# A change to a kernel

A Trainium2 kernel in Tile. Each change is traced through the code before it is run; then its result is given, and at the end why.

## The inputs

From the reference program:

~~~python
kernel_name = 'mk_xattn_seq_d1_seqx_r2_879c67'
_drawn_inputs = setup_inputs
def setup_inputs(seed: int=0):
    np.random.seed(seed)
    _w = jnp.asarray
    def _rec_inputs():
        import jax
        import jax.numpy as jnp
        _rk = jax.random.key(seed)
        x = 7.22e-05 + 1 * jax.random.normal(jax.random.fold_in(_rk, 1), (32, 256, 1024), jnp.float32)
        _lenS = 256 - jax.random.randint(jax.random.fold_in(_rk, 7), (32,), 0, max(1, 256 // 4) + 1, jnp.int32)
        _lenS2 = 256 - jax.random.randint(jax.random.fold_in(_rk, 8), (32,), 0, max(1, 256 // 4) + 1, jnp.int32)
        _ctx_2048P = jax.random.normal(jax.random.fold_in(_rk, 11), (32, 16, 1024), jnp.float32)
        _ctx_2048c = jax.random.dirichlet(jax.random.fold_in(_rk, 511), 0.3 * jnp.ones((16,), jnp.float32), (32, 256))
        _ctx_2048t = jnp.einsum('bsk,bkd->bsd', _ctx_2048c, _ctx_2048P)
        _ctx_2048t = _ctx_2048t * jax.lax.rsqrt(jnp.mean(jnp.square(_ctx_2048t)) + 1e-12) * 0.953939
        ctx_2048 = 4.13588e-05 + 0.999923 * (_ctx_2048t + 0.3 * jax.random.normal(jax.random.fold_in(_rk, 611), (32, 256, 1024), jnp.float32))
        return (x, ctx_2048)
    x, ctx_2048 = _rec_inputs()
    def _L0_xattn_setup():
        import jax, jax.numpy as jnp
        import numpy as np
        B, C, N = (8, 256, 1024)
        key = jax.random.key(seed)
        ks = jax.random.split(key, 7)
        s = 1.0 / np.sqrt(C)
        return {'x': jax.random.normal(ks[0], (B, C, N), dtype=jnp.float32), 'y': jax.random.normal(ks[1], (B, C, N), dtype=jnp.float32), 'w_qk': jax.random.normal(ks[2], (C, C), dtype=jnp.float32) * s, 'w_v': jax.random.normal(ks[3], (C, C), dtype=jnp.float32) * s, 'b_v': jax.random.normal(ks[4], (C,), dtype=jnp.float32) * s, 'w_t': jax.random.normal(ks[5], (C, C), dtype=jnp.float32) * s, 'b_t': jax.random.normal(ks[6], (C,), dtype=jnp.float32) * s}
    _L0_xattn_all = _L0_xattn_setup()
    _L0_xattn_in = {k: v for k, v in _L0_xattn_all.items() if k in ('w_qk', 'w_v', 'b_v', 'w_t', 'b_t')}
    del _L0_xattn_all
    return {'x': x, 'ctx_2048': ctx_2048, 'L0_xattn_w_qk': _L0_xattn_in['w_qk'], 'L0_xattn_w_v': _L0_xattn_in['w_v'], 'L0_xattn_b_v': _L0_xattn_in['b_v'], 'L0_xattn_w_t': _L0_xattn_in['w_t'], 'L0_xattn_b_t': _L0_xattn_in['b_t']}
def setup_inputs(seed=0):
    import zlib
    import numpy as np
    out = dict(_drawn_inputs(seed))
    spreads = {}
    factors = {}
    for name, (base, spread) in spreads.items():
        noise = np.random.default_rng([zlib.crc32(name.encode()), seed]).standard_normal(out[name].shape)
        drawn = base * np.exp(spread * noise) if base else spread * noise
        out[name] = jnp.asarray(drawn.astype(out[name].dtype))
    for name, factor in factors.items():
        out[name] = (out[name] * factor).astype(out[name].dtype)
    return out
~~~

## The kernel

This version passes the check below. Parts that the changes do not touch are left out, as marked.

~~~python
from contextlib import ExitStack, nullcontext
import concourse.bass as bass
import concourse.tile as tile
from concourse import mybir
from concourse.bass import ts
from concourse.masks import make_identity
from concourse._compat import with_exitstack
F32 = mybir.dt.float32
F32R = mybir.dt.float32r
AF = mybir.ActivationFunctionType
ALU = mybir.AluOpType
AX = mybir.AxisListType
class Plan:
    SEEN = 0.06
    class Op:
        pass
    def __init__(self):
        self.ops, self.writer, self.readers = [], {}, {}
    def add(self, engine, busy, lag, reads, writes, trace, port=0.0, early=0.0):
        op = Plan.Op()
        op.at, op.engine, op.busy, op.lag, op.port, op.trace = len(self.ops), engine, busy, lag, port, trace
        op.early = early
        op.needs = {}
        def need(other):
            if other is not None and other is not op and not (other.engine == engine == "pe"):
# ... lines 26 to 31 stand in the diff
                need(other)
        for r in reads:
            self.readers.setdefault(r, []).append(op)
        for w in writes:
            self.writer[w] = op
            self.readers[w] = []
        self.ops.append(op)
    def order(self):
        ops = self.ops
        behind, before, last = {}, {}, None
        for op in ops:
            op.feeds = []
        for op in ops:
            for other in op.needs.values():
                other.feeds.append(op)
            if op.engine == "pe":
                if last is not None:
                    behind[last.at], before[op.at] = op, last
                last = op
        for op in reversed(ops):
            due = [f.due - op.busy - op.lag - self.SEEN for f in op.feeds]
            if op.at in behind:
                due.append(behind[op.at].due - op.busy)
            op.due = min(due, default=0.0) - op.early
        left = [len(op.needs) + (op.at in before) for op in ops]
        can = [0.0] * len(ops)
        free, ready, held, out = {}, {}, 0.0, []
        for op in ops:
            free.setdefault(op.engine, 0.0)
            if not left[op.at]:
                ready.setdefault(op.engine, []).append(op)
        while len(out) < len(ops):
            start, engine = min(
                (max(free[e], min(can[op.at] for op in some)), e) for e, some in ready.items() if some
            )
            within = start + self.LOOK
            op = min((o for o in ready[engine] if can[o.at] <= within), key=lambda o: (o.due, o.at))
            ready[engine].remove(op)
            t = max(free[engine], can[op.at])
            busy, done = op.busy, op.busy + op.lag
            if engine == "dve" and op.port and held > t:
                done = held - t + op.port
                busy, held = done, t + done
                free["pool"] = max(free["pool"], held)
            if engine == "pool" and op.port:
                held = t + op.port
            op.start = t
            free[engine] = t + busy
            out.append(op)
            nexts = [(f, t + done + self.SEEN) for f in op.feeds]
            if op.at in behind:
                nexts.append((behind[op.at], t + busy))
            for f, when in nexts:
                can[f.at] = max(can[f.at], when)
                left[f.at] -= 1
                if not left[f.at]:
                    ready.setdefault(f.engine, []).append(f)
        self.span = max(op.start + op.busy + op.lag for op in ops)
        return out
    def emit(self):
        best = None
        for look in (0.0, 0.15, 0.3):
            self.LOOK = look
            out = self.order()
            if best is None or self.span < best[0]:
                best = self.span, out
        self.span, out = best
# ... lines 99 to 114 stand in the diff
    ctx: ExitStack,
    tc: tile.TileContext,
    x: bass.AP,
    y: bass.AP,
    w_qk: bass.AP,
    w_v: bass.AP,
    b_v: bass.AP,
    w_t: bass.AP,
    b_t: bass.AP,
    out: bass.AP,
):
    nc = tc.nc
    B, C, N = x.shape
    P = 128
    KC = C // P
    NT = N // P
    MB = 512
    MH = N // MB
    HT = NT // 2
    EPS = 1e-7
    G32 = 32
    NG = P // G32
    NB = N // G32
    UP = 4096.0
    FORMS = 3
# ... lines 140 to 146 stand in the diff
    class InOrder:
        def __init__(self, engine):
            self.engine = engine
            self.last = None
        def __getattr__(self, name):
            def call(*args, **kwargs):
                behind = nullcontext() if self.last is None else tc.issue_after(self.last.ins)
                with behind:
                    self.last = getattr(self.engine, name)(*args, **kwargs)
# ... lines 156 to 158 left out
    plan = Plan()
    def on_pe(count, columns, reads, writes, trace):
        plan.add("pe", count * max(columns / 2400 + 1 / 75, 1 / 9), 0.163, reads, writes, trace)
    def on_act(columns, reads, writes, trace, more=0.0):
        plan.add("act", columns / 1200 + 0.1 + more, 0.09, reads, writes, trace)
    def on_dve(columns, reads, writes, trace):
        plan.add("dve", columns / 960 + 0.16, 0.0, reads, writes, trace)
    def dve_in_sbuf(columns, reads, writes, trace):
        busy = columns / 960 + 0.07
        plan.add("dve", busy, 0.0, reads, writes, trace, port=busy)
    def dve_small(busy, reads, writes, trace):
        plan.add("dve", busy, 0.0, reads, writes, trace)
    def on_pool(columns, reads, writes, trace):
        busy = columns * 2.25 / 1024 + 0.12
        plan.add("pool", busy, 0.0, reads, writes, trace, port=busy)
    def by_sync(landing, reads, writes, trace):
        plan.add("sync", 0.4, landing, reads, writes, trace)
    def by_act(landing, reads, writes, trace):
        plan.add("act", 0.4, landing, reads, writes, trace)
    def by_pool(landing, reads, writes, trace):
        plan.add("pool", 1.2, landing, reads, writes, trace)
    def value(v):
        return v.bitcast(F32)
    def flat(p):
        return p.rearrange("p h m -> p (h m)")
    def accumulate(into, from_):
        pool.dma_start(into, from_, accum_op=ALU.add)
    few = const.tile([P, P], F32, name="few")
    parts = const.tile([P, NB, NG + 1], F32, name="parts")
    sc = const.tile([P, NB, 1], F32, name="sc")
    ubias = const.tile([P, KC, 1], F32, name="ubias")
    xbias = const.tile([P, KC, 1], F32, name="xbias")
    gw, vw, tw = (const.tile([P, FORMS, KC, C], F32R, name=name) for name in ("gw", "vw", "tw"))
    xf = one.tile([P, FORMS, KC, N], F32R, name="xf")
    gf = one.tile([P, FORMS, KC, N], F32R, name="gf")
    uf = [one.tile([P, FORMS, HT * C], F32R, name=f"uf{q}") for q in range(MH)]
# ... lines 195 to 201 stand in the diff
    acc = one.tile([P, N], F32, name="acc")
    rc = one.tile([P, N], F32, name="rc")
    small = one.tile([P, 3, NT, 1], F32, name="small")
    wtb = one.tile([P, KC], F32, name="wtb")
    nbias = one.tile([P, KC, 1], F32, name="nbias")
    banks = ps_m.tile([P, 8, MB], F32, name="banks")
    def pair(j):
        return banks[:, 2 * j : 2 * j + 2]
    def in_pair(j):
        return [f"bank{2 * j}", f"bank{2 * j + 1}"]
    def matmul(into, lhs, rhs, start, stop):
        pe.matmul(into, lhs, rhs, start=start, stop=stop, skip_group_check=True)
    turn = [0, 1]
    def next_pair():
        j = turn.pop(0)
        turn.append(j)
        return j
# ... lines 219 to 237 stand in the diff
                N, [name[LOW], name[REST]], [name[LOW]],
                lambda: pool.tensor_tensor(f[:, LOW], value(f[:, LOW]), value(f[:, REST]), ALU.add),
# ... lines 240 to 246 stand in the diff
        return [f"xf{j}{k}{h}" for h in halves]
    def load_x(b):
# ... lines 249 to 255 stand in the diff
                    lambda: pool.tensor_tensor(xf[:, REST, k], xr[:, k], value(xf[:, HIGH, k]), ALU.subtract),
                )
                on_act(
                    N, x_names(HIGH, k), x_names(LOW, k),
# ... lines 260 to 266 stand in the diff
    def channels(j_pair, w, w_name, i, first=True, j_order=ORDER):
        both = pair(j_pair)
        for h in range(MH):
            for j in j_order:
                def of(h=h, j=j):
                    for k in range(KC):
                        matmul(
                            both[:, h], w[:, j, k, ts(i, P)], xf[:, j, k, ts(h, MB)],
                            first and j == j_order[0] and k == 0, j == j_order[-1] and k == KC - 1,
                        )
                on_pe(
                    KC, MB, [f"{w_name}{j}{k}" for k in range(KC)] + [f"xf{j}{k}{h}" for k in range(KC)],
                    [in_pair(j_pair)[h]], of,
                )
    def right(j_pair, forms, names):
        p, at = flat(pair(j_pair)), in_pair(j_pair)
        on_act(N, at, names[0], lambda: act.mul(forms[0], p, 1.0 / UP))
        on_dve(
            N, at + names[0], names[1],
            lambda: dve.scalar_tensor_tensor(forms[1], value(forms[0]), -UP, p, ALU.mult, ALU.add),
        )
        on_dve(
            N, at + names[1], names[2],
            lambda: dve.scalar_tensor_tensor(forms[2], p, 1.0 / UP, value(forms[1]), ALU.mult, ALU.subtract),
        )
    def key_forms(j_pair, i):
        right(j_pair, [gf[:, j, i] for j in range(FORMS)], [[f"gf{j}{i}"] for j in range(FORMS)])
    def keys(b, i):
        j = next_pair()
        channels(j, gw, "gw", i)
        key_forms(j, i)
    def values(b, q, j_pair):
        p = pair(j_pair)
        for t in range(HT):
            for j in ORDER:
                def of(t=t, j=j):
                    for k in range(KC):
                        matmul(
                            p[:, t // 2, ts(t % 2, C)], xf[:, j, k, ts(q * HT + t, P)], vw[:, j, k],
                            t % 2 == 0 and j == ORDER[0] and k == 0, j == ORDER[-1] and k == KC - 1,
                        )
                on_pe(
                    KC, C, [f"vw{j}"] + [f"xf{j}{k}{q}" for k in range(KC)], [in_pair(j_pair)[t // 2]], of
                )
        right(j_pair, [uf[q][:, j] for j in range(FORMS)], [[f"uf{q}{j}"] for j in range(FORMS)])
    def straight(b, c, j_pair):
        channels(j_pair, tw, "tw", c)
        p = flat(pair(j_pair))
        on_act(
            N, in_pair(j_pair) + ["bias"], [f"xe{c}"],
            lambda: act.activation(xe[:, c], p, AF.Identity, bias=xbias[:, c], scale=1.0),
        )
    def energy(b, n):
        jp = next_pair()
        s, e = (b * MH + n // HT) % NY, n % NE
        both, at, f = pair(jp), in_pair(jp), ef[n % NE]
        for h in range(MH):
            for j in ORDER:
                def of(h=h, j=j):
                    for k in range(KC):
                        matmul(
                            both[:, h], yf[s][:, j, k, ts(n % HT, P)], gf[:, j, k, ts(h, MB)],
                            j == ORDER[0] and k == 0, j == ORDER[-1] and k == KC - 1,
                        )
                on_pe(KC, MB, [f"yf{s}{j}"] + [f"gf{j}{k}" for k in range(KC)], [at[h]], of)
# ... lines 332 to 361 stand in the diff
        if len(channels_) == 1:
# ... lines 363 to 369 stand in the diff
                ),
# ... lines 371 to 377 stand in the diff
        )
        s = sc[:, :, 0]
        def moved(out_, in_):
            dve.tensor_reduce(out_, in_.unsqueeze(2), AX.X, ALU.add)
        def small_ops():
            for a in range(1, NG):
                moved(parts[:G32, :, a], parts[ts(a, G32), :, 0])
            dve.tensor_reduce(s[:G32], parts[:G32], AX.X, ALU.add)
# ... lines 386 to 388 left out
        dve_small(1.4, ["parts"], ["sc", "parts"], small_ops)
        dve_small(
            1.25, ["sc"], ["rc"],
            lambda: dve.transpose(rc.rearrange("p (j r) -> p j r", r=G32), sc.to_broadcast([P, NB, G32])),
        )
    def finish(b):
        for c in range(KC):
            def of(c=c):
                p = flat(pair(2 + c))
                on_dve(
                    N, in_pair(2 + c) + ["rc", "bias"], [f"z{c}"],
                    lambda: dve.scalar_tensor_tensor(z[:, c], p, ubias[:, c], rc, ALU.add, ALU.mult),
                )
                on_pool(
                    N, [f"z{c}", f"xe{c}"], [f"z{c}"],
# ... lines 404 to 410 stand in the diff
                )
                by_sync(2.6, [f"z{c}"], [f"stored{c}"], lambda: sync.dma_start(out[b, ts(c, P)], z[:, c]))
            of()
# ... lines 414 to 424 stand in the diff
            def of(c=c, h=h):
                p = pair(2 + c)[:, h]
                on_dve(
# ... lines 428 to 433 stand in the diff
        for h in range(MH):
            cuts = [(0, MB)] if (c, h) != (KC - 1, MH - 1) else [(0, MB // 2), (MB // 2, MB)]
            for lo, hi in cuts:
                for j in ORDER:
                    def of(h=h, j=j, lo=lo, hi=hi):
                        for k in range(KC):
                            matmul(
                                p[:, h, lo:hi], tw[:, j, k, ts(c, P)], xf[:, j, k, h * MB + lo : h * MB + hi],
                                False, j == ORDER[-1] and k == KC - 1,
                            )
                    on_pe(
                        KC, hi - lo, [f"tw{j}{k}" for k in range(KC)] + [f"xf{j}{k}{h}" for k in range(KC)],
                        [in_pair(2 + c)[h]], of,
                    )
                def piece(h=h, lo=lo, hi=hi):
                    at = slice(h * MB + lo, h * MB + hi)
                    on_dve(
                        hi - lo, [in_pair(2 + c)[h], f"xo{c}", "bias", f"stored{c}"], [f"z{c}{h}{lo}"],
                        lambda: dve.scalar_tensor_tensor(
                            z[:, c, at], p[:, h, lo:hi], nbias[:, c], xo[:, c, at], ALU.max, ALU.add
                        ),
                    )
                    by_sync(
                        2.1, [f"z{c}{h}{lo}"], [],
                        lambda: sync.dma_start(out[b, ts(c, P), at], z[:, c, at]),
                    )
                piece()
    stage = z.rearrange("p k n -> p (k n)")
    work = xe.rearrange("p k n -> p (k n)")
    def two(j):
        return stage[:, 2 * j * C : 2 * (j + 1) * C].rearrange("p (k c) -> p k c", k=KC)
    wqk, wv, wt = two(0), two(1), two(2)
    ident = two(3)[:, 0, :P]
    bt = two(3)[:, 0, P : P + KC].rearrange("p (k o) -> p k o", o=1)
    bv = two(3)[:, 1]
    wtT = acc[:, : KC * C]
    IN_Z = ["z0", "z1"]
    for k, (by, dma) in enumerate(((by_sync, sync), (by_act, act))):
        by(2.9, [], [f"wqk{k}"], lambda k=k, dma=dma: dma.dma_start(wqk[:, k], w_qk[ts(k, P)]))
    for h in range(MH):
        for k, (by, dma) in enumerate(((by_sync, sync), (by_act, act))):
            by(
                3.9 + h, [], [f"xr{k}{h}"],
                lambda k=k, h=h, dma=dma: dma.dma_start(xr[:, k, ts(h, MB)], x[0, ts(k, P), ts(h, MB)]),
            )
    by_sync(6.0, [], ["wt"], lambda: sync.dma_start(wt, w_t.rearrange("(k p) c -> p k c", p=P)))
    by_act(6.0, [], ["wv"], lambda: act.dma_start(wv, w_v.rearrange("(k p) c -> p k c", p=P)))
    plan.add("dve", 0.2, 0.0, [], ["few"], lambda: dve.memset(few, 0.0))
    plan.add("dve", 0.2, 0.0, [], ["parts"], lambda: dve.memset(parts[:, :, NG], EPS))
    plan.add("pool", 0.6, 0.0, [], ["ident"], lambda: make_identity(nc, ident))
    def fp32_on_pe(count, columns, reads, writes, trace):
        plan.add("pe", count * (columns * 4 / 2400 - 0.08), 0.163, reads, writes, trace)
    fp32_on_pe(
        5, P, ["few"], ["bank7"],
        lambda: [pe.matmul(banks[:, 7, :P], few, few, start=True, stop=True) for _ in range(5)],
    )
    def square(bank, left, right, reads, writes):
        for i in range(KC):
# ... lines 492 to 522 stand in the diff
    def first_x(h):
        at = ts(h, MB)
        for k in range(KC):
            def of(k=k):
                high, low, rest = (xf[:, j, k, at] for j in range(FORMS))
                raw, (nh, nl, nr) = xr[:, k, at], (x_names(j, k, (h,)) for j in range(FORMS))
                on_act(MB, [f"xr{k}{h}"], nh, lambda: act.copy(high, raw))
                add = dve_in_sbuf if k == 0 else on_pool
                on = dve if k == 0 else pool
                add(
                    MB, [f"xr{k}{h}"] + nh, nr,
                    lambda: on.tensor_tensor(rest, raw, value(high), ALU.subtract),
                )
                dve_in_sbuf(
                    MB, nh + nr, nl,
                    lambda: dve.scalar_tensor_tensor(
                        low, value(high), 1.0 / UP, value(rest), ALU.mult, ALU.add
                    ),
                )
            of()
    done = {}
    def first_keys(j, k, h):
        done[h] = done.get(h, 0) + 1
        start, stop = done[h] == 1, done[h] == FORMS * KC
        def of():
            for i in range(KC):
                matmul(pair(i)[:, h], gw[:, j, k, ts(i, P)], xf[:, j, k, ts(h, MB)], start, stop)
        on_pe(KC, MB, [f"gw{j}{k}", f"xf{j}{k}{h}"], [f"bank{2 * i + h}" for i in range(KC)], of)
        if all(done.get(g) == FORMS * KC for g in range(MH)):
            for i in range(KC):
                key_forms(i, i)
    def turned():
# ... lines 555 to 582 stand in the diff
        product = work[:, N + KC * C :].rearrange("p (k c) -> p k c", k=KC)
        def of():
            dve.tensor_tensor(product, wt, bv.unsqueeze(1).to_broadcast([P, KC, C]), ALU.mult)
            dve.tensor_reduce(wtb, product, AX.X, ALU.add)
            dve.tensor_scalar(ubias[:, :, 0], wtb, EPS, None, ALU.mult)
            dve.tensor_tensor(xbias[:, :, 0], bt[:, :, 0], wtb, ALU.subtract)
            dve.tensor_scalar(nbias[:, :, 0], xbias[:, :, 0], -1.0, None, ALU.mult)
        plan.add("dve", 2.0, 0.0, ["wt", "bv", "bt", "z1", "xe1"], ["bias"], of)
# ... lines 591 to 597 stand in the diff
            value_weights()
        elif token == "b":
            biases()
        elif token[0] == "x":
            first_x(int(token[1]))
        elif token[0] == "f":
            first_keys("HLR".index(token[1]), int(token[2]), int(token[3]))
        elif token == "y":
# ... lines 606 to 608 left out
    def high_pair():
        j = upper.pop(0)
        upper.append(j)
        return j
    def do(b, token):
        kind, free = token[0], token.endswith("^")
        n = int(token[1]) if len(token) > 1 else 0
        more = b + 1 < B
        if kind == "E":
            energy(b, n)
        elif kind == "A":
            attention(b, n)
        elif kind == "a":
            attention(b, NT - 1, (n,))
        elif kind == "V":
            values(b, n, high_pair() if free else next_pair())
        elif kind == "W":
            straight(b, n, high_pair() if free else next_pair())
        elif kind == "S":
            sums(b)
        elif kind == "O":
            finish(b)
        elif kind == "R":
# ... lines 632 to 637 stand in the diff
            if 2 * b + n < MH * B:
                load_y(2 * b + n)
        elif kind == "X":
            load_x(b + 1)
        elif kind == "k":
            keys(b + 1, n)
        elif kind == "v":
            values(b + 1, n, next_pair())
        else:
            raise ValueError(token)
    for token in SET_UP.split():
        set_up(token)
    for b in range(B):
        for token in (FIRST if b == 0 else LAST if b == B - 1 else STEADY).split():
            do(b, token)
    plan.emit()
_INS = [
    "x", "ctx_2048", "L0_xattn_w_qk", "L0_xattn_w_v", "L0_xattn_b_v", "L0_xattn_w_t", "L0_xattn_b_t",
]
_OUTS = [((32, 256, 1024), "float32")]
def kernel(**inputs):
    import numpy as _np
    import concourse.bacc as _bacc
# ... lines 661 to 665 left out
    for name in _INS:
        a = _np.ascontiguousarray(inputs[name])
        arrays[f"in_{name}_dram"] = a
        args.append(nc.dram_tensor(f"in_{name}_dram", a.shape, _mybir.dt.from_np(a.dtype), kind="ExternalInput").ap())
    for i, (shape, dtype) in enumerate(_OUTS):
        dt = _mybir.dt.from_np(_np.dtype(dtype))
        args.append(nc.dram_tensor(f"out_{i}_dram", shape, dt, kind="ExternalOutput").ap())
# ... lines 673 to 677 left out
~~~

## The check

Each version is built for the chip and then run in the instruction-level simulator with its race detector on. The run must end, and the outputs must be finite and agree with the reference within bounds. A version can fail by a data race, a semaphore race, a deadlock, NaN or inf, wrong values, a read of memory that it has not written, or a refusal by the build. The simulator fills memory that was never written with NaN and refuses most reads of bytes that still belong to an earlier tile. Tile gives a tile its slot at its first write; tiles of one tag take their slots in the order in which the code first writes them, while other ready work may be reordered; a deadlock over slots is found when the kernel is built.

## Change 1, to the kernel above

~~~diff
--- before.py
+++ after.py
@@ -26,6 +26,10 @@
                 op.needs[other.at] = other
         for r in reads:
             need(self.writer.get(r))
+            if r.startswith("bank"):
+                for other in self.readers.get(r, ()):
+                    if other.engine != engine:
+                        need(other)
         for w in writes:
             need(self.writer.get(w))
             for other in self.readers.get(w, ()):
@@ -99,16 +103,16 @@
         for op in out:
             op.trace()
 SET_UP = (
-    "G x0 x1 fH00 fH10 fH01 fH11 T fR00 fR10 fR01 fR11 Q fL00 fL10 fL01 fL11 y b"
+    "x1 G fH11 x0 T fL11 fH01 fR00 fH10 fL01 fR10 Q fR11 fH00 b fL10 y fL00 fR01"
 )
 FIRST = (
-    "V0 V1^ E0 E1 W0^ W1^ E2 X A0 E3 A1 E4 A2 E5 A3 E6 A4 E7 A5 Y2 A6 k1 S Y3 A7 k0 v0 O"
+    "V1^ V0 W0^ E0 E1 W1^ E2 A0 E3 A1 A2 E4 E5 A3 E6 A4 E7 Y2 A5 S X A6 k0 A7 O k1 v0 Y3"
 )
 STEADY = (
-    "V1^ E0 E1 W0^ W1^ E2 X A0 E3 A1 E4 A2 E5 A3 E6 A4 E7 A5 Y2 A6 k1 S Y3 A7 k0 v0 O"
+    "W1^ E0 E1 V1^ W0^ X E2 A0 E3 A1 A2 E4 E5 A3 E6 A4 E7 A5 A6 S k1 A7 k0 Y2 Y3 v0 O"
 )
 LAST = (
-    "V1^ E0 E1 E2 A0 E3 A1 E4 A2 E5 A3 E6 A4 R E7 A5 A6 S a0 a1 D0 D1 F0 F1"
+    "E0 E1 V1^ E2 A0 E3 A1 E4 A2 A3 E5 E6 A4 E7 A5 S A6 a0 a1 W0 D1 R F1 G0"
 )
 @with_exitstack
 def kernel_body(
@@ -140,7 +144,7 @@
     HIGH, LOW, REST = range(FORMS)
     ORDER = (HIGH, REST, LOW)
     NY = 2
-    NE = 3
+    NE = 4
     const = ctx.enter_context(tc.tile_pool(name="const", bufs=1))
     ps_m = ctx.enter_context(tc.tile_pool(name="ps_m", bufs=1, space=bass.MemoryType.PSUM))
     one = ctx.enter_context(tc.tile_pool(name="one", bufs=1))
@@ -195,7 +199,7 @@
     yf = [one.tile([P, FORMS, KC, MB], F32R, name=f"yf{i}") for i in range(NY)]
     ef = [one.tile([P, FORMS, N], F32R, name=f"ef{i}") for i in range(NE)]
     xr = one.tile([P, KC, N], F32, name="xr")
-    yr = [one.tile([P, KC, MB], F32, name=f"yr{i}") for i in range(NY)]
+    yr = one.tile([P, KC, MB], F32, name="yr")
     xo = one.tile([P, KC, N], F32, name="xo")
     xe = one.tile([P, KC, N], F32, name="xe")
     z = one.tile([P, KC, N], F32, name="z")
@@ -219,19 +223,19 @@
     def load_y(q, direct=False):
         b, half = divmod(q, MH)
         s = q % NY
-        f, r = yf[s], yr[s]
+        f, r = yf[s], yr
         name = {j: f"yf{s}{j}" for j in ORDER}
         from_ = y[b].rearrange("(k p) n -> p k n", p=P)[:, :, ts(half, MB)]
-        by_sync(4.3, [], [f"yr{s}"], lambda: sync.dma_start(r, from_))
-        on_act(N, [f"yr{s}"], [name[HIGH]], lambda: act.copy(f[:, HIGH], r))
+        by_sync(7.0, [], ["yr"], lambda: sync.dma_start(r, from_))
+        on_act(N, ["yr"], [name[HIGH]], lambda: act.copy(f[:, HIGH], r))
         if direct:
             on_pool(
-                N, [f"yr{s}", name[HIGH]], [name[REST]],
+                N, ["yr", name[HIGH]], [name[REST]],
                 lambda: pool.tensor_tensor(f[:, REST], r, value(f[:, HIGH]), ALU.subtract),
             )
         else:
             on_act(N, [name[HIGH]], [name[REST]], lambda: act.mul(f[:, REST], value(f[:, HIGH]), -1.0))
-            by_pool(5.2, [name[REST]], [name[REST]], lambda: accumulate(f[:, REST], from_))
+            by_pool(9.0, [name[REST]], [name[REST]], lambda: accumulate(f[:, REST], from_))
         on_act(N, [name[HIGH]], [name[LOW]], lambda: act.mul(f[:, LOW], value(f[:, HIGH]), 1.0 / UP))
         if direct:
             on_pool(
@@ -240,7 +244,7 @@
             )
         else:
             by_pool(
-                4.0, [name[LOW], name[REST]], [name[LOW]],
+                8.0, [name[LOW], name[REST]], [name[LOW]],
                 lambda: accumulate(value(f[:, LOW]), value(f[:, REST])),
             )
     def x_names(j, k, halves=range(MH)):
@@ -249,7 +253,7 @@
         for k in range(KC):
             def of(k=k):
                 raw = [f"xr{k}{h}" for h in range(MH)]
-                by_sync(3.1, [], raw, lambda: sync.dma_start(xr[:, k], x[b, ts(k, P)]))
+                by_sync(6.0, [], raw, lambda: sync.dma_start(xr[:, k], x[b, ts(k, P)]))
                 on_act(N, raw, x_names(HIGH, k), lambda: act.copy(xf[:, HIGH, k], xr[:, k]))
                 on_pool(
                     N, raw + x_names(HIGH, k), x_names(REST, k),
@@ -260,7 +264,7 @@
                     lambda: act.mul(xf[:, LOW, k], value(xf[:, HIGH, k]), 1.0 / UP),
                 )
                 by_pool(
-                    5.0, x_names(LOW, k) + x_names(REST, k), x_names(LOW, k),
+                    9.0, x_names(LOW, k) + x_names(REST, k), x_names(LOW, k),
                     lambda: accumulate(value(xf[:, LOW, k]), value(xf[:, REST, k])),
                 )
             of()
@@ -332,30 +336,37 @@
         p = flat(both)
         low, rs, ri = (small[:, i, n] for i in range(3))
         nm = {i: f"small{i}{n}" for i in range(3)}
-        he, le, re = (f"ef{e}{j}" for j in (HIGH, LOW, REST))
+        names = {j: [f"ef{e}{j}{h}" for h in range(MH)] for j in ORDER}
         on_dve(N, at, [nm[0]], lambda: dve.tensor_reduce(low, p, AX.X, ALU.min))
         on_act(
             N, at + [nm[0]], at + [nm[1]],
             lambda: act.activation(p, p, AF.Exp, bias=low, scale=-1.0, accum_out=rs), more=0.193,
         )
         dve_small(0.18, [nm[1]], [nm[2]], lambda: dve.reciprocal(ri, rs))
-        on_act(N, at + [nm[2]], [he], lambda: act.mul(f[:, HIGH], p, ri))
-        on_dve(
-            N, at + [nm[2], he], [re],
-            lambda: dve.scalar_tensor_tensor(f[:, REST], p, ri, value(f[:, HIGH]), ALU.mult, ALU.subtract),
-        )
-        on_act(N, [he], [le], lambda: act.mul(f[:, LOW], value(f[:, HIGH]), 1.0 / UP))
+        def halves(h):
+            ph, to, a = both[:, h], f[:, :, ts(h, MB)], acc[:, ts(h, MB)]
+            high, rest = names[HIGH][h], names[REST][h]
+            on_act(MB, [at[h], nm[2]], [high], lambda: act.mul(to[:, HIGH], ph, ri))
+            on_dve(
+                MB, [at[h], nm[2], high], [rest],
+                lambda: dve.scalar_tensor_tensor(
+                    to[:, REST], ph, ri, value(to[:, HIGH]), ALU.mult, ALU.subtract
+                ),
+            )
+            if n == 0:
+                on_dve(MB, [at[h], nm[2]], [f"acc{h}"], lambda: dve.tensor_scalar(a, ph, ri, None, ALU.mult))
+            else:
+                on_dve(
+                    MB, [at[h], nm[2], f"acc{h}"], [f"acc{h}"],
+                    lambda: dve.scalar_tensor_tensor(a, ph, ri, a, ALU.mult, ALU.add),
+                )
+        for h in range(MH):
+            halves(h)
+        on_act(N, names[HIGH], names[LOW], lambda: act.mul(f[:, LOW], value(f[:, HIGH]), 1.0 / UP))
         on_pool(
-            N, [le, re], [le],
+            N, names[LOW] + names[REST], names[LOW],
             lambda: pool.tensor_tensor(f[:, LOW], value(f[:, LOW]), value(f[:, REST]), ALU.add),
         )
-        if n == 0:
-            on_dve(N, at + [nm[2]], ["acc"], lambda: dve.tensor_scalar(acc, p, ri, None, ALU.mult))
-        else:
-            on_dve(
-                N, at + [nm[2], "acc"], ["acc"],
-                lambda: dve.scalar_tensor_tensor(acc, p, ri, acc, ALU.mult, ALU.add),
-            )
     def attention(b, n, channels_=range(KC)):
         u, f = uf[n // HT][:, :, ts(n % HT, C)], ef[n % NE]
         steps = [(j, c, h) for j in ORDER for c in channels_ for h in range(MH)]
@@ -363,7 +374,7 @@
             steps = [(j, c, h) for c in channels_ for h in range(MH) for j in ORDER]
         for j, c, h in steps:
             on_pe(
-                1, MB, [f"uf{n // HT}{j}", f"ef{n % NE}{j}"], [in_pair(2 + c)[h]],
+                1, MB, [f"uf{n // HT}{j}", f"ef{n % NE}{j}{h}"], [in_pair(2 + c)[h]],
                 lambda j=j, c=c, h=h: matmul(
                     pair(2 + c)[:, h], u[:, j, ts(c, P)], f[:, j, ts(h, MB)],
                     n == 0 and j == ORDER[0], n == NT - 1 and j == ORDER[-1],
@@ -371,7 +382,7 @@
             )
     def sums(b):
         dve_small(
-            1.235, ["acc"], ["parts"],
+            1.235, ["acc0", "acc1"], ["parts"],
             lambda: dve.tensor_reduce(
                 parts[:, :, 0], acc.rearrange("p (j r) -> p j r", r=G32), AX.X, ALU.add, apply_transpose=True
             ),
@@ -404,7 +415,7 @@
                     lambda: pool.tensor_tensor(z[:, c], z[:, c], xe[:, c], ALU.add),
                 )
                 on_act(N, [f"z{c}"], [f"z{c}"], lambda: act.activation(z[:, c], z[:, c], AF.Relu))
-                by_sync(3.1, [], [f"xo{c}"], lambda: sync.dma_start(xo[:, c], x[b, ts(c, P)]))
+                by_sync(6.0, [], [f"xo{c}"], lambda: sync.dma_start(xo[:, c], x[b, ts(c, P)]))
                 on_pool(
                     N, [f"z{c}", f"xo{c}"], [f"z{c}"],
                     lambda: pool.tensor_tensor(z[:, c], z[:, c], xo[:, c], ALU.add),
@@ -414,11 +425,12 @@
     def ready_end(b):
         for c in range(KC):
             def of(c=c):
-                by_sync(3.1, [], [f"xo{c}"], lambda: sync.dma_start(xo[:, c], x[b, ts(c, P)]))
-                on_act(
-                    N, [f"xo{c}", "bias"], [f"xo{c}"],
-                    lambda: act.activation(xo[:, c], xo[:, c], AF.Identity, bias=xbias[:, c], scale=1.0),
-                )
+                by_sync(6.0, [], [f"xo{c}"], lambda: sync.dma_start(xo[:, c], x[b, ts(c, P)]))
+                if c == KC - 1:
+                    on_act(
+                        N, [f"xo{c}", "bias"], [f"xo{c}"],
+                        lambda: act.activation(xo[:, c], xo[:, c], AF.Identity, bias=xbias[:, c], scale=1.0),
+                    )
             of()
     def divided(c):
         for h in range(MH):
@@ -428,6 +440,26 @@
                     MB, [in_pair(2 + c)[h], "rc", "bias"], [in_pair(2 + c)[h]],
                     lambda: dve.scalar_tensor_tensor(p, p, ubias[:, c], rc[:, ts(h, MB)], ALU.add, ALU.mult),
                 )
+            of()
+    def beside(b, c):
+        for h in range(MH):
+            def of(h=h):
+                at = ts(h, MB)
+                p, zh = pair(2 + c)[:, h], z[:, c, at]
+                piece = f"z{c}{h}"
+                on_dve(
+                    MB, [in_pair(2 + c)[h], "rc", "bias", f"stored{c}"], [piece],
+                    lambda: dve.scalar_tensor_tensor(zh, p, ubias[:, c], rc[:, at], ALU.add, ALU.mult),
+                )
+                on_pool(
+                    MB, [piece, f"xe{c}"], [piece],
+                    lambda: pool.tensor_tensor(zh, zh, xe[:, c, at], ALU.add),
+                )
+                dve_in_sbuf(
+                    MB, [piece, f"xo{c}"], [piece],
+                    lambda: dve.scalar_tensor_tensor(zh, zh, 0.0, xo[:, c, at], ALU.max, ALU.add),
+                )
+                by_sync(2.1, [piece], [], lambda: sync.dma_start(out[b, ts(c, P), at], zh))
             of()
     def end(b, c):
         p = pair(2 + c)
@@ -492,31 +524,27 @@
             def of(i=i):
                 for k in range(KC):
                     matmul(
-                        banks[:, bank, ts(i, C)], left[:, k, ts(i, P)], right[:, k],
-                        i == 0 and k == 0, k == KC - 1,
+                        banks[:, bank + i, :C], left[:, k, ts(i, P)], right[:, k], k == 0, k == KC - 1
                     )
-            fp32_on_pe(KC, C, reads, [writes[i], f"bank{bank}"], of)
-    def weights(to, name, bank, by, d, d_name, parts_):
-        for i in range(parts_):
-            n = KC * C // parts_
-            at = slice(i * n, (i + 1) * n)
-            p, dd = banks[:, bank, at], d[:, at]
-            high, low, rest = (to[:, j].rearrange("p k c -> p (k c)")[:, at] for j in range(FORMS))
-            ks = [i] if parts_ > 1 else range(KC)
-            names = {j: [f"{name}{j}{k}" for k in ks] for j in range(FORMS)}
-            from_ = [f"{name}in{k}" for k in ks] + [f"bank{bank}"]
-            def of(p=p, dd=dd, high=high, low=low, rest=rest, n=n, names=names, from_=from_, i=i):
-                on_act(n, from_, names[HIGH], lambda: act.mul(high, p, by))
+            fp32_on_pe(KC, C, reads, [writes[i], f"bank{bank + i}"], of)
+    def weights(to, name, bank, by, d, d_name):
+        for i in range(KC):
+            def of(i=i):
+                p, dd = banks[:, bank + i, :C], d[:, ts(i, C)]
+                high, low, rest = (to[:, j, i] for j in range(FORMS))
+                names = [[f"{name}{j}{i}"] for j in range(FORMS)]
+                from_ = [f"{name}in{i}", f"bank{bank + i}"]
+                on_act(C, from_, names[HIGH], lambda: act.mul(high, p, by))
                 on_dve(
-                    n, from_ + names[HIGH] + ["xe0"], [f"{d_name}{i}"],
+                    C, from_ + names[HIGH] + ["xe0"], [f"{d_name}{i}"],
                     lambda: dve.scalar_tensor_tensor(dd, p, by, value(high), ALU.mult, ALU.subtract),
                 )
                 dve_in_sbuf(
-                    n // 2, [f"{d_name}{i}", "xe0"], names[LOW],
+                    C // 2, [f"{d_name}{i}", "xe0"], names[LOW],
                     lambda: dve.tensor_scalar(low, dd, UP, None, ALU.mult),
                 )
                 on_dve(
-                    n, from_ + names[LOW], names[REST],
+                    C, from_ + names[LOW], names[REST],
                     lambda: dve.scalar_tensor_tensor(rest, p, by, value(low), ALU.mult, ALU.subtract),
                 )
             of()
@@ -555,28 +583,28 @@
         def of():
             for i in range(KC):
                 for k in range(KC):
-                    pe.transpose(banks[:, 5, i * C + k * P : i * C + (k + 1) * P], wt[:, k, ts(i, P)], ident)
-        plan.add("pe", 0.6, 0.163, ["wt", "ident", "z1"], ["bank5"], of)
-        on_act(KC * C, ["bank5"], ["wtT"], lambda: act.copy(wtT, banks[:, 5]))
+                    pe.transpose(banks[:, 7, i * C + k * P : i * C + (k + 1) * P], wt[:, k, ts(i, P)], ident)
+        plan.add("pe", 0.6, 0.163, ["wt", "ident", "z1"], ["bank7"], of)
+        on_act(KC * C, ["bank7"], ["wtT"], lambda: act.copy(wtT, banks[:, 7]))
         high, low, rest = (tw[:, j].rearrange("p k c -> p (k c)") for j in range(FORMS))
         d = work[:, N : N + KC * C]
         names = [[f"tw{j}{k}" for k in range(KC)] for j in range(FORMS)]
-        on_act(KC * C, ["wtT", "acc"], names[HIGH], lambda: act.copy(high, wtT))
+        on_act(KC * C, ["wtT", "acc0", "acc1"], names[HIGH], lambda: act.copy(high, wtT))
         on_pool(
-            KC * C, ["wtT", "acc", "xe1"] + names[HIGH], ["twd"],
+            KC * C, ["wtT", "acc0", "acc1", "xe1"] + names[HIGH], ["twd"],
             lambda: pool.tensor_tensor(d, wtT, value(high), ALU.subtract),
         )
         on_act(KC * C, ["twd", "xe1"], names[LOW], lambda: act.mul(low, d, UP))
         on_pool(
-            KC * C, ["wtT", "acc"] + names[LOW], names[REST],
+            KC * C, ["wtT", "acc0", "acc1"] + names[LOW], names[REST],
             lambda: pool.tensor_tensor(rest, wtT, value(low), ALU.subtract),
         )
     def value_weights():
         square(
-            6, wv, wtT.rearrange("p (k c) -> p k c", k=KC), ["wv", "z0", "wtT", "acc"],
+            6, wv, wtT.rearrange("p (k c) -> p k c", k=KC), ["wv", "z0", "wtT", "acc0", "acc1"],
             [f"vwin{i}" for i in range(KC)],
         )
-        weights(vw, "vw", 6, -UP, work[:, KC * C : 2 * KC * C], "vwd", 1)
+        weights(vw, "vw", 6, -UP, work[:, KC * C : 2 * KC * C], "vwd")
     def biases():
         by_sync(7.0, [], ["bv"], lambda: sync.dma_start(bv, b_v.rearrange("(o c) -> o c", o=1).to_broadcast([P, C])))
         by_sync(7.0, [], ["bt"], lambda: sync.dma_start(bt, b_t.rearrange("(k p o) -> p k o", p=P, o=1)))
@@ -591,7 +619,7 @@
     def set_up(token):
         if token == "G":
             square(4, wqk, wqk, ["wqk0", "wqk1", "z0"], [f"gwin{i}" for i in range(KC)])
-            weights(gw, "gw", 4, -UP, work[:, : KC * C], "gwd", KC)
+            weights(gw, "gw", 4, -UP, work[:, : KC * C], "gwd")
         elif token == "T":
             turned()
         elif token == "Q":
@@ -632,6 +660,8 @@
             ready_end(b)
         elif kind == "D":
             divided(n)
+        elif kind == "G":
+            beside(b, n)
         elif kind == "F":
             end(b, n)
         elif kind == "Y":
~~~

### Trace

1. Hunks in order.
- `Plan.add`: readers of one bank on different engines now get an order.
- `SET_UP`, `FIRST`, `STEADY`, `LAST`: tokens reordered; `G0` and `W0` replace `D0`/`F0`.
- `NE = 4`: a fourth `ef`; `yr` becomes one tile.
- `load_y`, `load_x`, `finish`: landing estimates change, and `yr` is one name.
- `energy`: `ef` and `acc` names split by half.
- `attention`, `sums`: follow those names.
- `ready_end`: bias only for channel 1. `beside`: new.
- `square`/`weights`: one bank per `i`, so G uses 4 and 5, Q uses 6 and 7. `turned`: bank 5 becomes bank 7.

2. Space. Per partition: `gw`,`vw`,`tw` 3*6144 = 18432; `xf`,`gf`, both `uf`, both `yf` 4*24576 = 98304; four `ef` 49152; `xr`,`xo`,`xe`,`z` 32768; `yr` 4096; `acc`,`rc` 8192. That is 210944. Small tiles: 512 + 640 + 128 + 96, and four 8-byte tiles padded to 32, give 1504. Total 212448, against about 208 KiB = 212992 in the Trainium skill's SBUF page. It fits by about 400 bytes.

3. New order edges. `need(other)` only names ops already added, and PE runs in its added order, so every edge points backwards. `left` always drains and no cycle is possible.

4. First keys. For h=1 the order is fH11, fL11, fH01, fL01, fR11, fR01: six. For h=0 it is fR00, fH10, fR10, fH00, fL10, fL00: six. `start` falls on fH11 and fR00, `stop` on fR01 and fL00; `i` separates banks 2i+h. `key_forms` is added once, at fR01. `x1` and `G` precede fH11 and `x0` precedes fH01 and fR00, so writers of `gw` and `xf` are registered in time.

5. Banks in set-up. `square` sets start at `k == 0` in bank + i. The PSUM page says a starting matmul clears its whole 2 KiB bank, and each `i` now has its own. `turned` puts 4*128 = 512 fp32 in bank 7, after the warm-up; its act copy reads bank7, and Q's second op writes bank7, so it waits for that copy. V1^ and W0^ on the upper pairs wait on registered bank readers.

6. `vw` names. `weights` writes `vw{j}{i}`, while `values` reads `[f"vw{j}"]`, which nobody writes. Does the plan then order V1^ behind the `vw` forms? Not by an edge from the name `vw{j}`. On pair 2 only planned start times would do so, and V1^ now comes first on an upper pair, without waiting for `key_forms`. The first value of `upper` is left out; pair 2 is the worst case, since its banks 4 and 5 are free early.

7. Times for that. `wt` lands near 7.7 us, T runs to 8.3, then fL11, fH01, fR00, fH10, fL01, fR10 at 0.45 each reach about 11.0. Q takes 2*0.69, to 12.4. Five more first-key ops reach about 14.65, where V1^ begins; its REST step comes near 14.9. The `vw` chain: act for i=0 near 11.9, for i=1 near 12.6. DVE work for both is 2*(0.43+0.20+0.43) = 2.1 from about 12.4, so the last REST starts near 14.1. `biases` (2.0 on DVE) has its data near 10.3 and ends near 12.3. `key_forms` starts after 14.65. The forms are emitted first by well under a microsecond. This is an estimate; an inversion would make PE read unwritten `vw`.

8. `weights` addressing. For `gw`, `to[:, j, i]` is the same 256 columns as the former slice; `dd` is `d[:, ts(i, C)]`, inside `xe0` for both `gwd` and `vwd`. The `xe0` reads keep `straight` behind them. `p` and `dd` bind per call of `of`.

9. `acc`. `wtT` is `acc[:, :512]`; its users read acc0 and acc1, so E0's write in either half waits for them. In `halves`, n=0 writes by `tensor_scalar`, n=4 and n=7 read and write `acc{h}`. In every string S follows E7, including LAST where S precedes A6, so all eight tiles are in the sum. `sums` reads both halves.

10. `ef`. REST, HIGH are written as `ef{e}{j}{h}`; LOW is scaled over both halves and then added on pool with both halves' names. `attention` reads `ef{n % NE}{j}{h}` exactly. With four slots, E4 rewrites ef0; in FIRST A0 is already added, and in every string E(n+4) follows A(n): LAST has A1 before E5, A2 before E6, A3 before E7.

11. `xf`, `gf`, `uf` reuse. STEADY: W1^, V1^, W0^ precede X. k1 and k0 follow E7, the last reader of `gf`; v0 follows A3, the last reader of `uf0`. V1^ of the next batch follows A7. FIRST has X after S with all its channel uses done. LAST has no X, so W0 and F1 still see the last `xf`.

12. `yr`. The second load writes "yr", whose act and direct pool readers are registered; the non-direct path refetches y from DRAM for accumulation. Y2 comes after E3 (yf0) and Y3 after E7 (yf1). The accumulating DMA reads and writes the same name, so it is ordered.

13. The end. Channel 0: `(p+ubias)*rc`, plus `xe0` made by W0, then `max(.,0)+xo0` with xo0 left raw. Channel 1: `max(z,nbias)+xo1`, with xbias added to xo1; the two formulas agree. `beside` waits on `stored0` before rewriting z; pool touches SBUF only. D1 precedes F1, and F1 adds on columns whose bits the attention matmuls set.

14. Weighing. Every renamed value has its writer except the old `vw{j}` mismatch, whose order depends on planned times; it looks to hold, narrowly. The riskiest new access is V1^'s read of `vw`, held by T and six first-key ops standing before Q and five after it. A pass is forecast; failing that, an unwritten read.

Verdict before the run: it passes the check (chance of passing: 71 in 100).

### Result

The version read memory that it had not written, or went out of bounds.

~~~text
RuntimeError: Attempt to read data for sbuf tensor vw_70 (id: 12) accessed memory that's uninitialized
~~~

## Trying a fix

Step 6 names the fault and step 7 misjudges the times: `vw_70` is the tile `vw`, read by `values` before its forms are emitted. The repair must put the names `weights` writes, `vw{j}{k}`, in that read; restoring token order would leave chance in place.

~~~diff
--- before.py
+++ after.py
@@ -311,5 +311,6 @@
                         )
                 on_pe(
-                    KC, C, [f"vw{j}"] + [f"xf{j}{k}{q}" for k in range(KC)], [in_pair(j_pair)[t // 2]], of
+                    KC, C, [f"vw{j}{k}" for k in range(KC)] + [f"xf{j}{k}{q}" for k in range(KC)],
+                    [in_pair(j_pair)[t // 2]], of,
                 )
         right(j_pair, [uf[q][:, j] for j in range(FORMS)], [[f"uf{q}{j}"] for j in range(FORMS)])
~~~

`Q` is added before `V1^`, so each form of `vw` has a registered writer and `order` must emit it ahead of the matmuls that read it. The new edges point backwards and allow no cycle, and no space is added. The remaining risk is another fault hidden behind this read, in the reordered end or the shared `yr`; the other printed names match their writers, so a pass is likely. Chance of passing: 85 in 100.

The patched version passed the check.

The run confirms that naming both slices of each form in `values` closes the unwritten read. That no earlier access was also at risk rests on the single planned order that ran, and the patched version was not run on a chip. It cures the fault: of `vw`, each op of `values` reads exactly the two slices now named. It gives up only the freedom to start V1^ ahead of them and keeps every line of the change.

## Why change 1 failed

In a plan that orders by names, a read itself puts its op behind the producer only where the read name has a registered writer, and Tile takes its dependences from the order in which `emit` traces the ops. The passing kernel had the same mismatch, but its V0 came first, on pair 0 from `turn = [0, 1]`, and waited for `key_forms`, which gave the forms time but no edge. A chip would be harmed: the matmul multiplies whatever the bytes hold (not run).

The trace in hindsight. Step 6 found the mismatch; step 7 then closed it with a timetable: "The forms are emitted first by well under a microsecond." Its arithmetic recounts correctly, but it serves the form ops as soon as their data arrive. `order` instead takes `key=lambda o: (o.due, o.at)`, and `op.due` comes from `op.feeds`. With the name mismatched, V1^'s ops for t=0 and t=1 are not among the feeds of the forms for i=1. With pair 3 for V1^, their deadline comes through the later writer of bank 7, V1^'s first op for t=2.

Between lie the PE ops for t=0 and t=1: 6 of 2 * 0.12 = 0.24 us each, so these forms could be rated about 1.4 us less urgent than needed. More urgent act and DVE work could pass them, and the margin in step 7 was about 0.8 us between planned starts (14.1 against 14.9).

Step 14 rested a pass on first-key ops, which give no edge from the forms to V1^. T and the six before Q delay Q and its forms as well as V1^, so only the five after Q give the forms time. The patched version passed with the same token strings, so the order of tokens needed no change. Step 2's total and step 4's counts agree with that pass.

To carry over. When a change reorders ops in a planner that orders by declared names, match the name of every read of produced data to a name that an earlier op writes. A name read only to hold off a later write, as `z0` in `square`, needs no earlier writer. A read of produced data whose name has no writer loses both the edge and the producer's deadline that this name would give, so an estimate of the times does not guarantee the order.
